# Accumulator start with block-diagonal weights, and reordered start-up loads, activation-table warm-up and index copies

A Trainium2 kernel in raw Bass, reviewed for correctness before it was run.

## The reference

~~~python
import numpy as np
import jax
import jax.numpy as jnp
def _softmax(x, axis=-1):
    return jax.nn.softmax(x, axis=axis)
def _gelu(x):
    return jax.nn.gelu(x, approximate=True)
def _silu(x):
    return jax.nn.silu(x)
def _sigmoid(x):
    return jax.nn.sigmoid(x)
def _layernorm(x, axis=-1, eps=1e-05):
    m = jnp.mean(x, axis=axis, keepdims=True)
    v = jnp.var(x, axis=axis, keepdims=True)
    return (x - m) / jnp.sqrt(v + eps)
def _scatter_add(tgt, idx, src, axis=0):
    return tgt.at[idx].add(src)
def _segment_sum(src, seg, n):
    return jax.ops.segment_sum(src, seg, n)
kernel_name = 'mk_gnn_preln_d2_gnn_r8_d22651'
def setup_inputs(seed: int=0):
    np.random.seed(seed)
    _w = jnp.asarray
    def _rec_inputs():
        import jax
        import jax.numpy as jnp
        _gk = jax.random.key(seed)
        x = -0.0005121 + 1.001 * jax.random.normal(jax.random.fold_in(_gk, 1), (6250, 64), jnp.float32)
        _s = jax.random.randint(jax.random.fold_in(_gk, 2), (100000,), 0, 6250, jnp.int32)
        _d = jax.random.randint(jax.random.fold_in(_gk, 3), (100000,), 0, 6250, jnp.int32)
        _loop = jnp.arange(6250, dtype=jnp.int32)
        src = jnp.concatenate([_s, _d, _loop])
        dst = jnp.concatenate([_d, _s, _loop])
        _o = jnp.argsort(dst, stable=True)
        src = src[_o]
        dst = dst[_o]
        edge_attr_16 = 0.000312547 + 1.00004 * jax.random.normal(jax.random.fold_in(_gk, 11), (206250, 16), jnp.float32)
        edge_attr_64 = -6.74381e-05 + 0.999835 * jax.random.normal(jax.random.fold_in(_gk, 12), (206250, 64), jnp.float32)
        return (x, src, dst, edge_attr_16, edge_attr_64)
    x, src, dst, edge_attr_16, edge_attr_64 = _rec_inputs()
    def _L0_gnn_setup():
        import jax, jax.numpy as jnp
        import numpy as np
        N_NODES = 6250
        N_EDGES = 125000
        IN_SIZE = 64
        OUT_SIZE = 64
        EDGE_DIM = 16
        BN_EPS = 1e-05
        GIN_EPS = 0.0
        key = jax.random.key(seed)
        ks = jax.random.split(key, 10)
        s = 1.0 / np.sqrt(IN_SIZE)
        return {'x': jax.random.normal(ks[0], (N_NODES, IN_SIZE), dtype=jnp.float32), 'edge_index': jax.random.randint(ks[1], (2, N_EDGES), 0, N_NODES, dtype=jnp.int64), 'edge_attr': jax.random.normal(ks[2], (N_EDGES, EDGE_DIM), dtype=jnp.float32), 'W_edge': jax.random.uniform(ks[3], (IN_SIZE, EDGE_DIM), jnp.float32, -s, s), 'b_edge': jnp.zeros((IN_SIZE,), jnp.float32), 'W1': jax.random.uniform(ks[4], (OUT_SIZE, IN_SIZE), jnp.float32, -s, s), 'b1': jnp.zeros((OUT_SIZE,), jnp.float32), 'gamma': jnp.ones((OUT_SIZE,), jnp.float32), 'beta': jnp.zeros((OUT_SIZE,), jnp.float32), 'W2': jax.random.uniform(ks[5], (OUT_SIZE, OUT_SIZE), jnp.float32, -1.0 / np.sqrt(OUT_SIZE), 1.0 / np.sqrt(OUT_SIZE)), 'b2': jnp.zeros((OUT_SIZE,), jnp.float32)}
    _L0_gnn_all = _L0_gnn_setup()
    _L0_gnn_in = {k: v for k, v in _L0_gnn_all.items() if k in ('W_edge', 'b_edge', 'W1', 'b1', 'gamma', 'beta', 'W2', 'b2')}
    del _L0_gnn_all
    def _L1_gnn_setup():
        import jax, jax.numpy as jnp
        import numpy as np
        N_NODES = 6250
        N_EDGES = 156250
        D_NODE = 64
        D_EDGE = 64
        M_OUT = 64
        U_OUT = 64
        key = jax.random.key(seed)
        k1, k2, k3, k4, k5, k6 = jax.random.split(key, 6)
        H = jax.random.normal(k1, (N_NODES, D_NODE), dtype=jnp.float32)
        Xe = jax.random.normal(k2, (N_EDGES, D_EDGE), dtype=jnp.float32)
        id_Xe = jax.random.randint(k3, (2, N_EDGES), 0, N_NODES, dtype=jnp.int64)
        M_W = jax.random.normal(k4, (M_OUT, D_NODE + D_EDGE), dtype=jnp.float32) * 0.05
        M_b = jnp.zeros((M_OUT,), dtype=jnp.float32)
        U_W = jax.random.normal(k5, (U_OUT, D_NODE + M_OUT), dtype=jnp.float32) * 0.05
        U_b = jnp.zeros((U_OUT,), dtype=jnp.float32)
        return {'H': H, 'Xe': Xe, 'id_Xe': id_Xe, 'M_W': M_W, 'M_b': M_b, 'U_W': U_W, 'U_b': U_b}
    _L1_gnn_all = _L1_gnn_setup()
    _L1_gnn_in = {k: v for k, v in _L1_gnn_all.items() if k in ('M_W', 'M_b', 'U_W', 'U_b')}
    del _L1_gnn_all
    return {'x': x, 'src': src, 'dst': dst, 'edge_attr_16': edge_attr_16, 'edge_attr_64': edge_attr_64, 'L0_gnn_W_edge': _L0_gnn_in['W_edge'], 'L0_gnn_b_edge': _L0_gnn_in['b_edge'], 'L0_gnn_W1': _L0_gnn_in['W1'], 'L0_gnn_b1': _L0_gnn_in['b1'], 'L0_gnn_gamma': _L0_gnn_in['gamma'], 'L0_gnn_beta': _L0_gnn_in['beta'], 'L0_gnn_W2': _L0_gnn_in['W2'], 'L0_gnn_b2': _L0_gnn_in['b2'], 'L1_gnn_M_W': _L1_gnn_in['M_W'], 'L1_gnn_M_b': _L1_gnn_in['M_b'], 'L1_gnn_U_W': _L1_gnn_in['U_W'], 'L1_gnn_U_b': _L1_gnn_in['U_b']}
def reference(x, src, dst, edge_attr_16, edge_attr_64, L0_gnn_W_edge, L0_gnn_b_edge, L0_gnn_W1, L0_gnn_b1, L0_gnn_gamma, L0_gnn_beta, L0_gnn_W2, L0_gnn_b2, L1_gnn_M_W, L1_gnn_M_b, L1_gnn_U_W, L1_gnn_U_b):
    import jax
    import jax.numpy as jnp
    def _L0_gnn_ref(x, edge_index, edge_attr, W_edge, b_edge, W1, b1, gamma, beta, W2, b2):
        import jax, jax.numpy as jnp
        import numpy as np
        N_NODES = 6250
        N_EDGES = 125000
        IN_SIZE = 64
        OUT_SIZE = 64
        EDGE_DIM = 16
        BN_EPS = 1e-05
        GIN_EPS = 0.0
        src = edge_index[0]
        dst = edge_index[1]
        ea = edge_attr @ W_edge.T + b_edge
        msg = jax.nn.relu(x[src] + ea)
        agg = jax.ops.segment_sum(msg, dst, num_segments=x.shape[0])
        h = (1.0 + GIN_EPS) * x + agg
        h = h @ W1.T + b1
        mean = jnp.mean(h, axis=0)
        var = jnp.var(h, axis=0)
        h = gamma * (h - mean) * jax.lax.rsqrt(var + BN_EPS) + beta
        h = jax.nn.relu(h)
        return h @ W2.T + b2
    def _L1_gnn_ref(H, Xe, id_Xe, M_W, M_b, U_W, U_b):
        import jax, jax.numpy as jnp
        import numpy as np
        N_NODES = 6250
        N_EDGES = 156250
        D_NODE = 64
        D_EDGE = 64
        M_OUT = 64
        U_OUT = 64
        features = H[id_Xe[0]]
        M_in = jnp.concatenate([features, Xe], axis=1)
        Y = jax.nn.relu(M_in @ M_W.T + M_b)
        Z = jax.ops.segment_sum(Y, id_Xe[1], num_segments=H.shape[0])
        U_in = jnp.concatenate([H, Z], axis=1)
        H_next = jax.nn.relu(U_in @ U_W.T + U_b)
        return H_next
    edge_index = jnp.stack([src, dst])
    h = jnp.maximum(_layernorm(x, axis=-1), 0.0)
    x = x + _L0_gnn_ref(h, edge_index, edge_attr_16, L0_gnn_W_edge, L0_gnn_b_edge, L0_gnn_W1, L0_gnn_b1, L0_gnn_gamma, L0_gnn_beta, L0_gnn_W2, L0_gnn_b2)
    h = jnp.maximum(_layernorm(x, axis=-1), 0.0)
    x = x + _L1_gnn_ref(h, edge_attr_64, edge_index, L1_gnn_M_W, L1_gnn_M_b, L1_gnn_U_W, L1_gnn_U_b)
    return x
_drawn_inputs = setup_inputs
def setup_inputs(seed=0):
    import zlib
    import numpy as np
    out = dict(_drawn_inputs(seed))
    spreads = {'L0_gnn_b_edge': (0.0, 0.417),
     'L0_gnn_b1': (0.0, 0.8),
     'L0_gnn_gamma': (1.0, 0.2),
     'L0_gnn_beta': (0.0, 0.329),
     'L0_gnn_b2': (0.0, 0.1),
     'L1_gnn_M_b': (0.0, 0.1),
     'L1_gnn_U_b': (0.0, 0.1)}
    factors = {}
    for name, (base, spread) in spreads.items():
        noise = np.random.default_rng([zlib.crc32(name.encode()), seed]).standard_normal(out[name].shape)
        drawn = base * np.exp(spread * noise) if base else spread * noise
        out[name] = jnp.asarray(drawn.astype(out[name].dtype))
    for name, factor in factors.items():
        out[name] = (out[name] * factor).astype(out[name].dtype)
    return out
~~~

## The kernel before

This version passed the check below.

~~~python
from contextlib import ExitStack
import numpy as np
import concourse.bass as bass
from concourse import mybir
F32 = mybir.dt.float32
I32 = mybir.dt.int32
ALU = mybir.AluOpType
ACT = mybir.ActivationFunctionType
AX_X = mybir.AxisListType.X
N = 6250
D = 64
EDGES = 206250
EDGE_DIM = (16, 64)
NODE_P = 125
NODE_COLS = N // NODE_P
P = 128
BATCH = 13
TILES = 1612
BATCHES = TILES // BATCH
PAIRS = BATCHES // 2
WINDOW = 64
PASSES = -(-N // WINDOW)
ACC_COLS = N + WINDOW + 6
GROUP = 8
GROUPS = [(j, min(GROUP, NODE_COLS - j)) for j in range(0, NODE_COLS, GROUP)]
NG = len(GROUPS)
COL_PAIRS = NODE_COLS // 2
START_GROUP = 4
START_GROUPS = [(q, min(START_GROUP, COL_PAIRS - q), h) for q in range(0, COL_PAIRS, START_GROUP) for h in range(2)]
STAT_CHUNK = 500
STAT_CHUNKS = [(c, min(STAT_CHUNK, N - c)) for c in range(0, N, STAT_CHUNK)]
LN_EPS = 1e-5
BN_EPS = 1e-5
assert NODE_P * NODE_COLS == N and TILES * P >= EDGES and BATCHES * BATCH == TILES and BATCHES % 2 == 0
assert BATCHES <= P
PARAMS = {}
PARAM_COLS = 0
for _name, _width in (("identity", P), ("iota", WINDOW), ("ones", P), ("w_edge", D), ("b_edge", D), ("b2", D), ("m_b", D), ("w1", D),
                      ("w2_twice", 2 * D), ("m_node_twice", 2 * D), ("m_edge", D), ("u_node", D), ("u_sum", D),
                      ("b1", 1), ("u_b", 1), ("gamma", 1), ("beta", 1), ("eps", 1)):
    PARAMS[_name] = slice(PARAM_COLS, PARAM_COLS + _width)
    PARAM_COLS += _width
class EdgeSems:
    def __init__(self, sem, layer):
        def pair(what):
            return [sem(f"{what}_l{layer}_s{s}") for s in range(2)]
        self.idx_ready = pair("idx_ready")
        self.gathers_begun = sem(f"gathers_begun_l{layer}")
        self.weighting_begun = sem(f"weighting_begun_l{layer}")
        self.pass_begun = sem(f"pass_begun_l{layer}")
        self.rows_landed = pair("rows_landed")
        self.attr_landed = pair("attr_landed")
        self.projected = pair("projected")
        self.added = pair("added")
        self.relu_done = pair("relu_done")
        self.onehot_done = pair("onehot_done")
        self.scattered = pair("scattered")
        self.window_copied = pair("window_copied")
        self.weighted = pair("weighted")
        self.accumulated = pair("accumulated")
def done(k):
    return k + 2
def freed(k):
    return k + 1
def build(nc, x, idx, dst, attr0, attr1, params, out):
    attrs = (attr0, attr1)
    table = [nc.dram_tensor(f"node_table_l{layer}", (N, D), F32, kind="Internal").ap() for layer in range(2)]
    with ExitStack() as ctx:
        def sb(name, shape, dt=F32):
            return ctx.enter_context(nc.sbuf_tensor(name, shape, dt))
        def ps(name, shape):
            return ctx.enter_context(nc.psum_tensor(name, shape, F32))
        def sem(name):
            return ctx.enter_context(nc.semaphore(name))
        par = sb("par", [P, PARAM_COLS])
        idx_all = sb("idx_all", [P, TILES + 2 * BATCH], I32)
        dst_int = sb("dst_int", [P, TILES], I32)
        rel = sb("rel", [P, TILES])
        idx_slot = sb("idx_slot", [P, 2, BATCH], I32)
        rows = sb("rows", [P, 2, BATCH * D])
        attr_buf = sb("attr_buf", [D, 2, BATCH * P])
        pre = sb("pre", [P, 2, BATCH * D])
        msg = sb("msg", [P, 2, BATCH * D])
        onehot = sb("onehot", [P, 2, BATCH, WINDOW])
        window = sb("window", [D, 2, WINDOW])
        acc = sb("acc", [D, ACC_COLS])
        zh = sb("zh", [2 * D, COL_PAIRS, NODE_P])
        hT = sb("hT", [2 * D, COL_PAIRS, NODE_P])
        xs = sb("xs", [NODE_P, NODE_COLS, D])
        xc = sb("xc", [NODE_P, NODE_COLS, D])
        sq = sb("sq", [NODE_P, NODE_COLS, D])
        ln_sum = sb("ln_sum", [NODE_P, NODE_COLS])
        ln_mean = sb("ln_mean", [NODE_P, NODE_COLS])
        ln_var = sb("ln_var", [NODE_P, NODE_COLS])
        ln_std = sb("ln_std", [NODE_P, NODE_COLS])
        ln_inv = sb("ln_inv", [NODE_P, NODE_COLS])
        ext = sb("ext", [P, 2, BATCHES])
        lohi = sb("lohi", [P, 4])
        base_row = sb("base_row", [1, BATCHES])
        base_int = sb("base_int", [1, BATCHES], I32)
        flags = sb("flags", [1, 4])
        flag_int = sb("flag_int", [1, 1], I32)
        bn = sb("bn", [D, len(STAT_CHUNKS), nc.vector.BN_STATS_DIM])
        bn_mv = sb("bn_mv", [D, nc.vector.BN_AGGR_DIM])
        bn_t = sb("bn_t", [D, 6])
        ps_edge = [ps(f"ps_edge{s}", [P, 1024]) for s in range(2)]
        ps_win = [ps(f"ps_win{s}", [P, 512]) for s in range(2)]
        ps_node = [ps(f"ps_node{s}", [P, 512]) for s in range(2)]
        acc_pairs = acc[:, 0:N].rearrange("f (p q h) -> f h q p", h=2, q=COL_PAIRS)
        acc_nodes = acc[:, 0:N].rearrange("f (p j) -> f j p", j=NODE_COLS)
        ps_post = ps_node[0][0:D, 0:WINDOW]
        iota = ps_node[1][:, 0:WINDOW]
        def prm(name, rows_n=P):
            return par[0:rows_n, PARAMS[name]]
        par_landed = sem("par_landed")
        x_landed = [sem(f"x_landed{g}") for g in range(NG)]
        dst_landed = sem("dst_landed")
        idx_landed = sem("idx_landed")
        range_v = sem("range_v")
        range_t = sem("range_t")
        windows_set = sem("windows_set")
        windows_ready = sem("windows_ready")
        def per_layer(what):
            return [sem(f"{what}_l{layer}") for layer in range(2)]
        summed = per_layer("summed")
        mean_done = per_layer("mean_done")
        centred = per_layer("centred")
        squared = per_layer("squared")
        var_done = per_layer("var_done")
        std_done = per_layer("std_done")
        inv_done = per_layer("inv_done")
        normed = per_layer("normed")
        turned = per_layer("turned")
        turn_copied = per_layer("turn_copied")
        rows_ready = per_layer("rows_ready")
        table_stored = per_layer("table_stored")
        start_mm = per_layer("start_mm")
        started = per_layer("started")
        sums_done = per_layer("sums_done")
        margin_set = sem("margin_set")
        pass_set = per_layer("pass_set")
        bn_stat = sem("bn_stat")
        bn_v = sem("bn_v")
        bn_std = sem("bn_std")
        bn_h = sem("bn_h")
        iota_set = sem("iota_set")
        b2_added = sem("b2_added")
        w2_done = sem("w2_done")
        x1_done = sem("x1_done")
        table_mm = sem("table_mm")
        u_turned = sem("u_turned")
        result_ready = sem("result_ready")
        out_stored = sem("out_stored")
        edge_sems = [EdgeSems(sem, layer) for layer in range(2)]
        block = ctx.enter_context(nc.Block())
        def spread(v, m):
            return v.unsqueeze(2).broadcast_to([NODE_P, m, D])
        def edge_passes(eng, one_pair, first_step=None, last_step=None):
            with eng.Fori(0, PAIRS) as k:
                one_pair(k, k)
            eng.wait_ge(windows_ready, 1)
            more = eng.value_load(flag_int[0:1, 0:1], min_val=0, max_val=1)
            with eng.If(more > 0):
                with eng.Fori(1, PASSES) as q:
                    if first_step is not None:
                        first_step(q)
                    with eng.Fori(0, PAIRS) as k:
                        one_pair(k, q * PAIRS + k)
                if last_step is not None:
                    last_step()
                eng.nop()
            with eng.Else():
                eng.nop()
            eng.nop()
        @block.sync
        def _(sp):
            for g, (j, m) in enumerate(GROUPS):
                sp.dma_start(xs[:, j:j + m, :], x[:, j:j + m, :]).then_inc(x_landed[g], 16)
            sp.dma_start(par[:, :], params).then_inc(par_landed, 16)
            sp.dma_start(dst_int[:, :], dst).then_inc(dst_landed, 16)
            sp.dma_start(idx_all[:, :], idx).then_inc(idx_landed, 16)
            for layer in range(2):
                e, kd = edge_sems[layer], EDGE_DIM[layer]
                rows_of = table[layer].rearrange("(p j) d -> p j d", j=NODE_COLS)
                for g, (j, m) in enumerate(GROUPS):
                    sp.wait_ge(rows_ready[layer], g + 1)
                    sp.dma_start(rows_of[:, j:j + m, :], sq[:, j:j + m, :]).then_inc(table_stored[layer], 16)
                def one_pair(k, n):
                    for s in range(2):
                        sp.wait_ge(e.projected[s], freed(n))
                        sp.dma_start(attr_buf[0:kd, s, :],
                                     attrs[layer][bass.ds(k * 2 + s, 1)].rearrange("a d e -> (a d) e"))\
                            .then_inc(e.attr_landed[s], 16)
                edge_passes(sp, one_pair)
            for g, (j, m) in enumerate(GROUPS):
                sp.wait_ge(result_ready, g + 1)
                sp.dma_start(out[:, j:j + m, :], xc[:, j:j + m, :]).then_inc(out_stored, 16)
            sp.wait_ge(out_stored, 16 * NG)
        @block.gpsimd
        def _(pool):
            pool.memset(acc[:, N:ACC_COLS], 0.0).then_inc(margin_set, 1)
            pool.wait_ge(margin_set, 1)
            def centre(layer, g):
                j, m = GROUPS[g]
                pool.wait_ge(mean_done[layer], g + 1)
                pool.tensor_tensor(xc[:, j:j + m, :], xs[:, j:j + m, :], spread(ln_mean[:, j:j + m], m),
                                   ALU.subtract).then_inc(centred[layer], 1)
            for step in range(NG + 1):
                if step < NG:
                    centre(0, step)
                if step >= 1:
                    j, m = GROUPS[step - 1]
                    pool.wait_ge(par_landed, 16)
                    pool.wait_ge(normed[0], step)
                    pool.tensor_tensor(sq[:, j:j + m, :], xc[:, j:j + m, :],
                                       prm("b_edge", NODE_P).unsqueeze(1).broadcast_to([NODE_P, m, D]), ALU.add)\
                        .then_inc(rows_ready[0], 1)
            for layer in range(2):
                e = edge_sems[layer]
                if layer == 1:
                    pool.wait_ge(turned[0], NG)
                    for g in range(NG):
                        centre(1, g)
                def one_pair(k, n):
                    for s in range(2):
                        pool.wait_ge(e.idx_ready[s], n + 1)
                        pool.wait_ge(e.added[s], freed(n))
                        pool.sem_inc(e.gathers_begun, 1)
                        for t in range(BATCH):
                            pool.indirect_dma_start(
                                out=rows[:, s, t * D:(t + 1) * D], out_offset=None, in_=table[layer],
                                in_offset=bass.IndirectOffsetOnAxis(ap=idx_slot[:, s, t:t + 1], axis=0),
                            ).then_inc(e.rows_landed[s], 16)
                pool.wait_ge(table_stored[layer], 16 * NG)
                edge_passes(pool, one_pair)
        @block.scalar
        def _(act):
            for e in edge_sems:
                for s in range(2):
                    act.sem_inc(e.relu_done[s], 1)
                    act.sem_inc(e.window_copied[s], 1)
            act.wait_ge(par_landed, 16)
            def square(layer, g):
                j, m = GROUPS[g]
                act.wait_ge(centred[layer], g + 1)
                act.activation(sq[:, j:j + m, :], xc[:, j:j + m, :], ACT.Square).then_inc(squared[layer], 1)
            def root(layer, g):
                j, m = GROUPS[g]
                act.wait_ge(var_done[layer], g + 1)
                act.activation(ln_std[:, j:j + m], ln_var[:, j:j + m], ACT.Sqrt,
                               bias=prm("eps", NODE_P), scale=1.0 / D).then_inc(std_done[layer], 1)
            def copy_turned(layer, g):
                j, m = GROUPS[g]
                act.wait_ge(turned[layer], g + 1)
                act.activation(hT[:, j // 2:(j + m) // 2, :],
                               ps_edge[g % 2][:, 0:512].rearrange("f (q p) -> f q p", p=P)[:, 0:m // 2, 0:NODE_P],
                               ACT.Copy).then_inc(turn_copied[layer], 1)
            def start_acc(layer):
                for c, (q, m, h) in enumerate(START_GROUPS):
                    act.wait_ge(start_mm[layer], c + 1)
                    act.activation(acc_pairs[:, h, q:q + m, :],
                                   ps_node[h][0:D, 0:m * NODE_P].rearrange("f (q p) -> f q p", p=NODE_P),
                                   ACT.Identity, bias=prm(("b1", "u_b")[layer], D)).then_inc(started[layer], 1)
            def edges(layer):
                e = edge_sems[layer]
                def one_pair(k, n):
                    for s in range(2):
                        act.wait_ge(e.added[s], done(n))
                        act.wait_ge(e.scattered[s], freed(n))
                        act.activation(msg[:, s, :], pre[:, s, :], ACT.Relu).then_inc(e.relu_done[s], 1)
                        act.wait_ge(e.scattered[s], done(n))
                        act.wait_ge(e.weighted[s], freed(n))
                        act.activation(window[:, s, :], ps_win[s][0:D, 0:WINDOW], ACT.Copy)\
                            .then_inc(e.window_copied[s], 1)
                edge_passes(act, one_pair)
            for step in range(NG + 1):
                if step >= 1:
                    root(0, step - 1)
                if step < NG:
                    square(0, step)
            for g in range(NG):
                copy_turned(0, g)
            start_acc(0)
            edges(0)
            act.wait_ge(bn_v, 1)
            act.activation(bn_t[:, 0:1], bn_mv[:, 1:2], ACT.Sqrt, bias=prm("eps", D)).then_inc(bn_std, 1)
            act.wait_ge(bn_v, 5)
            act.wait_ge(table_stored[0], 16 * NG)
            for step in range(-1, NG + 2):
                if step >= 2:
                    copy_turned(1, step - 2)
                if step + 1 < NG:
                    j, m = GROUPS[step + 1]
                    for h in range(2):
                        act.activation(zh[h * D:(h + 1) * D, j // 2:(j + m) // 2, :],
                                       acc_pairs[:, h, j // 2:(j + m) // 2, :], ACT.Relu,
                                       scale=bn_t[:, 2:3], bias=bn_t[:, 4:5]).then_inc(bn_h, 1)
                if 1 <= step <= NG:
                    root(1, step - 1)
                if 0 <= step < NG:
                    square(1, step)
            act.wait_ge(bn_h, 2 * NG)
            start_acc(1)
            edges(1)
        @block.tensor
        def _(pe):
            for e in edge_sems:
                for s in range(2):
                    pe.sem_inc(e.projected[s], 1)
                    pe.sem_inc(e.scattered[s], 1)
                    pe.sem_inc(e.weighted[s], 1)
            pe.wait_ge(par_landed, 16)
            def turn(layer, g):
                j, m = GROUPS[g]
                pe.wait_ge(normed[layer], g + 1)
                if g >= 2:
                    pe.wait_ge(turn_copied[layer], g - 1)
                for i in range(m // 2):
                    last = pe.transpose(ps_edge[g % 2][:, i * P:i * P + NODE_P],
                                        xc[:, j + 2 * i:j + 2 * i + 2, :].rearrange("p h d -> p (h d)"),
                                        prm("identity", NODE_P)[:, 0:NODE_P])
                last.then_inc(turned[layer], 1)
            def node_rows(to, features, weights, g):
                j, m = GROUPS[g]
                for i in range(m // 2):
                    last = pe.matmul(to[0:NODE_P, 2 * i * D:2 * (i + 1) * D], features[:, j // 2 + i, :],
                                     prm(weights), start=True, stop=True)
                return last
            def start_acc(layer):
                for c, (q, m, h) in enumerate(START_GROUPS):
                    if c >= 2:
                        pe.wait_ge(started[layer], c - 1)
                    pe.matmul(ps_node[h][0:D, 0:m * NODE_P],
                              par[h * D:(h + 1) * D, PARAMS[("w1", "u_node")[layer]]],
                              hT[h * D:(h + 1) * D, q:q + m, :], start=True, stop=True)\
                        .then_inc(start_mm[layer], 1)
                pe.wait_ge(started[layer], len(START_GROUPS))
            def edges(layer):
                e, kd = edge_sems[layer], EDGE_DIM[layer]
                weights = prm(("w_edge", "m_edge")[layer], kd)
                def one_pair(k, n):
                    for s in range(2):
                        pe.wait_ge(e.attr_landed[s], (n + 1) * 16)
                        pe.wait_ge(e.added[s], freed(n))
                        for t in range(BATCH):
                            last = pe.matmul(ps_edge[s][:, t * D:(t + 1) * D],
                                             attr_buf[0:kd, s, t * P:(t + 1) * P], weights,
                                             start=True, stop=True)
                        last.then_inc(e.projected[s], 1)
                        pe.wait_ge(e.relu_done[s], done(n))
                        pe.wait_ge(e.onehot_done[s], n + 1)
                        pe.wait_ge(e.window_copied[s], freed(n))
                        for t in range(BATCH):
                            last = pe.matmul(ps_win[s][0:D, 0:WINDOW], msg[:, s, t * D:(t + 1) * D],
                                             onehot[:, s, t, :], start=(t == 0), stop=(t == BATCH - 1))
                        last.then_inc(e.scattered[s], 1)
                        pe.wait_ge(e.window_copied[s], done(n))
                        pe.wait_ge(e.accumulated[1 - s], done(n) if s else freed(n))
                        pe.sem_inc(e.weighting_begun, 1)
                        pe.matmul(ps_post, prm(("w1", "u_sum")[layer], D), window[:, s, :],
                                  start=True, stop=True).then_inc(e.weighted[s], 1)
                edge_passes(pe, one_pair)
            for g in range(NG):
                turn(0, g)
            pe.wait_ge(range_v, 3)
            for i in range(2):
                last = pe.transpose(ps_win[0][0:BATCHES, P * i:P * i + P], ext[:, i, :], prm("identity"))
            last.then_inc(range_t, 1)
            pe.wait_ge(range_v, 6)
            for i in range(2):
                last = pe.transpose(ps_win[1][0:1, P * i:P * i + BATCHES], lohi[0:BATCHES, 2 * i:2 * i + 1],
                                    prm("identity", BATCHES)[:, 0:BATCHES])
            last.then_inc(range_t, 1)
            pe.wait_ge(range_v, 10)
            pe.matmul(ps_win[0][:, 0:BATCHES], prm("ones", 1), base_row[:, :], start=True, stop=True)\
                .then_inc(range_t, 1)
            pe.wait_ge(turn_copied[0], NG)
            start_acc(0)
            pe.wait_ge(windows_ready, 1)
            edges(0)
            pe.wait_ge(sums_done[0], 1)
            for step in range(-1, NG + 2):
                if step >= 2:
                    g = step - 2
                    turn(1, g)
                    pe.wait_ge(turn_copied[1], g + 1)
                    if g >= 2:
                        pe.wait_ge(rows_ready[1], g - 1)
                    node_rows(ps_win[g % 2], hT, "m_node_twice", g).then_inc(table_mm, 1)
                if step + 1 < NG:
                    g = step + 1
                    pe.wait_ge(bn_h, 2 * (g + 1))
                    if g >= 2:
                        pe.wait_ge(x1_done, g - 1)
                    node_rows(ps_node[g % 2], zh, "w2_twice", g).then_inc(w2_done, 1)
            pe.wait_ge(x1_done, NG)
            start_acc(1)
            pe.wait_ge(rows_ready[1], NG)
            edges(1)
            pe.wait_ge(sums_done[1], 1)
            for g, (j, m) in enumerate(GROUPS):
                if g >= 2:
                    pe.wait_ge(result_ready, g - 1)
                for i in range(m):
                    last = pe.transpose(ps_node[g % 2][0:NODE_P, i * D:(i + 1) * D], acc_nodes[:, j + i, :],
                                        prm("identity", D)[:, 0:D])
                last.then_inc(u_turned, 1)
        @block.vector
        def _(dve):
            for e in edge_sems:
                for s in range(2):
                    dve.sem_inc(e.added[s], 1)
                    dve.sem_inc(e.accumulated[s], 1)
            def mean(layer, g):
                j, m = GROUPS[g]
                dve.tensor_reduce(ln_sum[:, j:j + m], xs[:, j:j + m, :], AX_X, ALU.add).then_inc(summed[layer], 1)
                dve.wait_ge(summed[layer], g + 1)
                dve.tensor_scalar(ln_mean[:, j:j + m], ln_sum[:, j:j + m], 1.0 / D, None, ALU.mult)\
                    .then_inc(mean_done[layer], 1)
            def variance(layer, g):
                j, m = GROUPS[g]
                dve.wait_ge(squared[layer], g + 1)
                dve.tensor_reduce(ln_var[:, j:j + m], sq[:, j:j + m, :], AX_X, ALU.add).then_inc(var_done[layer], 1)
            def norm(layer, g):
                j, m = GROUPS[g]
                dve.wait_ge(std_done[layer], g + 1)
                dve.reciprocal(ln_inv[:, j:j + m], ln_std[:, j:j + m]).then_inc(inv_done[layer], 1)
                dve.wait_ge(inv_done[layer], g + 1)
                dve.scalar_tensor_tensor(out=xc[:, j:j + m, :], in0=xc[:, j:j + m, :], scalar=0.0,
                                         in1=spread(ln_inv[:, j:j + m], m), op0=ALU.max, op1=ALU.mult)\
                    .then_inc(normed[layer], 1)
            def window_starts():
                dve.wait_ge(dst_landed, 16)
                dve.tensor_copy(rel[:, :], dst_int[:, :]).then_inc(range_v, 1)
                for i, op in enumerate((ALU.min, ALU.max)):
                    dve.wait_ge(range_v, 1)
                    dve.tensor_reduce(ext[:, i, :], rel[:, :].rearrange("p (b t) -> p b t", t=BATCH), AX_X, op)\
                        .then_inc(range_v, 1)
                dve.wait_ge(range_t, 1)
                for i, op in enumerate((ALU.min, ALU.max)):
                    dve.tensor_reduce(lohi[0:BATCHES, i:i + 1], ps_win[0][0:BATCHES, P * i:P * i + P], AX_X, op)\
                        .then_inc(range_v, 1)
                dve.wait_ge(range_v, 5)
                dve.tensor_tensor(lohi[0:BATCHES, 2:3], lohi[0:BATCHES, 1:2], lohi[0:BATCHES, 0:1], ALU.subtract)\
                    .then_inc(range_v, 1)
                dve.wait_ge(range_t, 2)
                dve.tensor_reduce(flags[:, 0:1], ps_win[1][0:1, P:P + BATCHES], AX_X, ALU.max).then_inc(range_v, 1)
                dve.wait_ge(range_v, 7)
                dve.tensor_scalar(flags[:, 1:2], flags[:, 0:1], float(WINDOW), None, ALU.is_lt).then_inc(range_v, 1)
                dve.tensor_scalar(flags[:, 2:3], flags[:, 0:1], float(WINDOW), None, ALU.is_ge).then_inc(range_v, 1)
                dve.wait_ge(range_v, 8)
                dve.tensor_scalar(base_row[:, :], ps_win[1][0:1, 0:BATCHES], flags[:, 1:2], None, ALU.mult)\
                    .then_inc(range_v, 1)
                dve.wait_ge(range_v, 10)
                dve.tensor_copy(flag_int[:, :], flags[:, 2:3]).then_inc(windows_set, 1)
                dve.tensor_copy(base_int[:, :], base_row[:, :]).then_inc(windows_set, 1)
                dve.wait_ge(range_t, 3)
                dve.tensor_tensor(rel[:, :].rearrange("p (b t) -> p b t", t=BATCH),
                                  rel[:, :].rearrange("p (b t) -> p b t", t=BATCH),
                                  ps_win[0][:, 0:BATCHES].unsqueeze(2).broadcast_to([P, BATCHES, BATCH]),
                                  ALU.subtract).then_inc(windows_set, 1)
                dve.wait_ge(windows_set, 3)
                dve.sem_inc(windows_ready, 1)
            def set_iota(layer):
                dve.wait_ge(started[layer], len(START_GROUPS))
                dve.tensor_copy(iota, prm("iota")).then_inc(iota_set, 1)
                dve.wait_ge(iota_set, layer + 1)
            def copy_idx(layer, s, batch):
                dve.tensor_copy(idx_slot[:, s, :], idx_all[:, bass.ds(batch * BATCH, BATCH)])\
                    .then_inc(edge_sems[layer].idx_ready[s], 1)
            def edges(layer):
                e = edge_sems[layer]
                def one_pair(k, n):
                    for s in range(2):
                        batch = k * 2 + s
                        dve.wait_ge(e.scattered[s], freed(n))
                        dve.tensor_tensor(onehot[:, s, :, :],
                                          iota.unsqueeze(1).broadcast_to([P, BATCH, WINDOW]),
                                          rel[:, bass.ds(batch * BATCH, BATCH)].unsqueeze(2)
                                          .broadcast_to([P, BATCH, WINDOW]),
                                          ALU.is_equal).then_inc(e.onehot_done[s], 1)
                        dve.wait_ge(e.rows_landed[s], (n + 1) * 16 * BATCH)
                        dve.wait_ge(e.projected[s], done(n))
                        dve.wait_ge(e.relu_done[s], freed(n))
                        dve.tensor_tensor(pre[:, s, :], ps_edge[s][:, 0:BATCH * D], rows[:, s, :], ALU.add)\
                            .then_inc(e.added[s], 1)
                        copy_idx(layer, s, batch + 2)
                        start = dve.value_load(base_int[0:1, bass.ds(batch, 1)], min_val=0, max_val=N)
                        dve.wait_ge(e.weighted[s], done(n))
                        dve.wait_ge(e.accumulated[1 - s], done(n) if s else freed(n))
                        dve.tensor_tensor(acc[:, bass.ds(start, WINDOW)], acc[:, bass.ds(start, WINDOW)],
                                          ps_post, ALU.add).then_inc(e.accumulated[s], 1)
                def move_windows(by, at):
                    dve.tensor_scalar(rel[:, :], rel[:, :], -float(by), None, ALU.add).then_inc(pass_set[layer], 1)
                    dve.tensor_scalar(base_row[:, :], base_row[:, :], float(by), None, ALU.add)\
                        .then_inc(pass_set[layer], 1)
                    dve.wait_ge(pass_set[layer], at + 2)
                    dve.tensor_copy(base_int[:, :], base_row[:, :]).then_inc(pass_set[layer], 1)
                    dve.wait_ge(pass_set[layer], at + 3)
                    dve.sem_inc(e.pass_begun, 1)
                def next_pass(q):
                    dve.wait_ge(e.accumulated[1], q * PAIRS + 1)
                    move_windows(WINDOW, (q - 1) * 3)
                def first_pass_again():
                    dve.wait_ge(e.accumulated[1], PASSES * PAIRS + 1)
                    move_windows(-WINDOW * (PASSES - 1), (PASSES - 1) * 3)
                edge_passes(dve, one_pair, next_pass, first_pass_again)
            dve.wait_ge(idx_landed, 16)
            for s in range(2):
                copy_idx(0, s, s)
            for step in range(NG + 1):
                if step < NG:
                    dve.wait_ge(x_landed[step], 16)
                    mean(0, step)
                if step >= 1:
                    variance(0, step - 1)
                    norm(0, step - 1)
            window_starts()
            dve.wait_ge(centred[0], NG)
            dve.tensor_tensor(xs[:, :, :], xs[:, :, :],
                              prm("b2", NODE_P).unsqueeze(1).broadcast_to([NODE_P, NODE_COLS, D]), ALU.add)\
                .then_inc(b2_added, 1)
            dve.wait_ge(par_landed, 16)
            set_iota(0)
            dve.wait_ge(margin_set, 1)
            edges(0)
            dve.drain().then_inc(sums_done[0], 1)
            dve.wait_ge(sums_done[0], 1)
            for s in range(2):
                copy_idx(1, s, s)
            for c, (a, w) in enumerate(STAT_CHUNKS):
                dve.bn_stats(bn[:, c, :], acc[:, a:a + w]).then_inc(bn_stat, 1)
            dve.wait_ge(bn_stat, len(STAT_CHUNKS))
            dve.bn_aggr(bn_mv[:, :], bn[:, :, :]).then_inc(bn_v, 1)
            dve.wait_ge(bn_std, 1)
            dve.reciprocal(bn_t[:, 1:2], bn_t[:, 0:1]).then_inc(bn_v, 1)
            dve.wait_ge(bn_v, 2)
            dve.tensor_tensor(bn_t[:, 2:3], bn_t[:, 1:2], prm("gamma", D), ALU.mult).then_inc(bn_v, 1)
            dve.wait_ge(bn_v, 3)
            dve.tensor_tensor(bn_t[:, 3:4], bn_t[:, 2:3], bn_mv[:, 0:1], ALU.mult).then_inc(bn_v, 1)
            dve.wait_ge(bn_v, 4)
            dve.tensor_tensor(bn_t[:, 4:5], prm("beta", D), bn_t[:, 3:4], ALU.subtract).then_inc(bn_v, 1)
            for step in range(NG + 2):
                if step < NG:
                    j, m = GROUPS[step]
                    dve.wait_ge(b2_added, 1)
                    dve.wait_ge(w2_done, step + 1)
                    dve.tensor_tensor(xs[:, j:j + m, :], xs[:, j:j + m, :],
                                      ps_node[step % 2][0:NODE_P, 0:m * D].rearrange("p (j d) -> p j d", d=D),
                                      ALU.add).then_inc(x1_done, 1)
                    dve.wait_ge(x1_done, step + 1)
                    mean(1, step)
                if 1 <= step <= NG:
                    variance(1, step - 1)
                if step >= 2:
                    g = step - 2
                    j, m = GROUPS[g]
                    dve.wait_ge(table_mm, g + 1)
                    dve.tensor_tensor(sq[:, j:j + m, :],
                                      ps_win[g % 2][0:NODE_P, 0:m * D].rearrange("p (j d) -> p j d", d=D),
                                      prm("m_b", NODE_P).unsqueeze(1).broadcast_to([NODE_P, m, D]), ALU.add)\
                        .then_inc(rows_ready[1], 1)
                if 1 <= step <= NG:
                    norm(1, step - 1)
            set_iota(1)
            edges(1)
            dve.drain().then_inc(sums_done[1], 1)
            for g, (j, m) in enumerate(GROUPS):
                dve.wait_ge(u_turned, g + 1)
                dve.scalar_tensor_tensor(out=xc[:, j:j + m, :],
                                         in0=ps_node[g % 2][0:NODE_P, 0:m * D].rearrange("p (j d) -> p j d", d=D),
                                         scalar=0.0, in1=xs[:, j:j + m, :], op0=ALU.max, op1=ALU.add)\
                    .then_inc(result_ready, 1)
def laid_out(x, src, dst, edge_attr_16, edge_attr_64, L0_gnn_W_edge, L0_gnn_b_edge, L0_gnn_W1, L0_gnn_b1,
             L0_gnn_gamma, L0_gnn_beta, L0_gnn_W2, L0_gnn_b2, L1_gnn_M_W, L1_gnn_M_b, L1_gnn_U_W, L1_gnn_U_b):
    def tiles(a, fill):
        padded = np.full(TILES * P, fill, np.int32)
        padded[:EDGES] = a
        return padded.reshape(TILES, P).T
    def features(a):
        padded = np.zeros((TILES * P, a.shape[1]), np.float32)
        padded[:EDGES] = a
        return np.ascontiguousarray(padded.reshape(BATCHES, BATCH * P, -1).transpose(0, 2, 1))
    params = np.zeros((P, PARAM_COLS), np.float32)
    def put(name, block):
        params[:block.shape[0], PARAMS[name]] = block
    def twice(w):
        both = np.zeros((2 * D, 2 * D), np.float32)
        both[:D, :D] = both[D:, D:] = w
        return both
    put("identity", np.eye(P, dtype=np.float32))
    put("iota", np.tile(np.arange(WINDOW, dtype=np.float32), (P, 1)))
    put("ones", np.ones((1, P), np.float32))
    put("eps", np.full((P, 1), LN_EPS, np.float32))
    put("w_edge", L0_gnn_W_edge.T)
    put("b_edge", np.tile(L0_gnn_b_edge, (P, 1)))
    put("w1", np.tile(L0_gnn_W1.T, (2, 1)))
    put("w2_twice", twice(L0_gnn_W2.T))
    put("b2", np.tile(L0_gnn_b2, (P, 1)))
    put("m_node_twice", twice(L1_gnn_M_W[:, :D].T))
    put("m_b", np.tile(L1_gnn_M_b, (P, 1)))
    put("m_edge", L1_gnn_M_W[:, D:].T)
    put("u_node", np.tile(L1_gnn_U_W[:, :D].T, (2, 1)))
    put("u_b", L1_gnn_U_b[:, None])
    put("u_sum", L1_gnn_U_W[:, D:].T)
    put("b1", L0_gnn_b1[:, None])
    put("gamma", L0_gnn_gamma[:, None])
    put("beta", L0_gnn_beta[:, None])
    idx = tiles(src, 0)
    return {
        "x": np.ascontiguousarray(x).reshape(NODE_P, NODE_COLS, D),
        "idx": np.ascontiguousarray(np.concatenate([idx, idx[:, :2 * BATCH]], axis=1)),
        "dst": np.ascontiguousarray(tiles(dst, N)),
        "attr0": features(edge_attr_16),
        "attr1": features(edge_attr_64),
        "params": params,
    }
def kernel(**inputs):
    import concourse.bacc as bacc
    from concourse.bass_utils import run_bass_kernel_spmd
    arrays = laid_out(**{name: np.asarray(a) for name, a in inputs.items()})
    nc = bacc.Bacc("TRN2", target_bir_lowering=False, num_devices=1)
    ins = [nc.dram_tensor(name, a.shape, mybir.dt.from_np(a.dtype), kind="ExternalInput").ap()
           for name, a in arrays.items()]
    out = nc.dram_tensor("out", (NODE_P, NODE_COLS, D), F32, kind="ExternalOutput").ap()
    build(nc, *ins, out)
    result = run_bass_kernel_spmd(nc, [arrays], core_ids=[0])
    return result.results[0]["out"].reshape(N, D)
~~~

## The change

The node term that seeds the accumulator is now computed for both node halves at once. Block-diagonal `w1_twice` and `u_node_twice` weights turn the 14 matmuls with 64×64 weights into 7 full 128×128 ones, and ScalarE evacuates each half with its own copy of the bias. The parameter, destination and index loads move to the ScalarE queue so that they are issued alongside the node loads on the sync queue. A tiny `Sqrt` on a spare cell brings in the activation table while those loads are in flight, and VectorE defers its index wait until after the first layernorm.

~~~diff
--- before.py
+++ after.py
@@ -25,19 +25,19 @@
 GROUPS = [(j, min(GROUP, NODE_COLS - j)) for j in range(0, NODE_COLS, GROUP)]
 NG = len(GROUPS)
 COL_PAIRS = NODE_COLS // 2
 START_GROUP = 4
-START_GROUPS = [(q, min(START_GROUP, COL_PAIRS - q), h) for q in range(0, COL_PAIRS, START_GROUP) for h in range(2)]
+START_GROUPS = [(q, min(START_GROUP, COL_PAIRS - q)) for q in range(0, COL_PAIRS, START_GROUP)]
 STAT_CHUNK = 500
 STAT_CHUNKS = [(c, min(STAT_CHUNK, N - c)) for c in range(0, N, STAT_CHUNK)]
 LN_EPS = 1e-5
 BN_EPS = 1e-5
 assert NODE_P * NODE_COLS == N and TILES * P >= EDGES and BATCHES * BATCH == TILES and BATCHES % 2 == 0
 assert BATCHES <= P
 PARAMS = {}
 PARAM_COLS = 0
-for _name, _width in (("identity", P), ("iota", WINDOW), ("ones", P), ("w_edge", D), ("b_edge", D), ("b2", D), ("m_b", D), ("w1", D),
-                      ("w2_twice", 2 * D), ("m_node_twice", 2 * D), ("m_edge", D), ("u_node", D), ("u_sum", D),
+for _name, _width in (("identity", P), ("iota", WINDOW), ("ones", P), ("w_edge", D), ("b_edge", D), ("b2", D), ("m_b", D), ("w1_twice", 2 * D),
+                      ("w2_twice", 2 * D), ("m_node_twice", 2 * D), ("m_edge", D), ("u_node_twice", 2 * D), ("u_sum", D),
                       ("b1", 1), ("u_b", 1), ("gamma", 1), ("beta", 1), ("eps", 1)):
     PARAMS[_name] = slice(PARAM_COLS, PARAM_COLS + _width)
     PARAM_COLS += _width
 class EdgeSems:
@@ -97,8 +97,9 @@
         ext = sb("ext", [P, 2, BATCHES])
         lohi = sb("lohi", [P, 4])
         base_row = sb("base_row", [1, BATCHES])
         base_int = sb("base_int", [1, BATCHES], I32)
+        spare = sb("spare", [1, 2])
         flags = sb("flags", [1, 4])
         flag_int = sb("flag_int", [1, 1], I32)
         bn = sb("bn", [D, len(STAT_CHUNKS), nc.vector.BN_STATS_DIM])
         bn_mv = sb("bn_mv", [D, nc.vector.BN_AGGR_DIM])
@@ -142,8 +143,9 @@
         bn_stat = sem("bn_stat")
         bn_v = sem("bn_v")
         bn_std = sem("bn_std")
         bn_h = sem("bn_h")
+        spare_set = sem("spare_set")
         iota_set = sem("iota_set")
         b2_added = sem("b2_added")
         w2_done = sem("w2_done")
         x1_done = sem("x1_done")
@@ -175,11 +177,8 @@
         @block.sync
         def _(sp):
             for g, (j, m) in enumerate(GROUPS):
                 sp.dma_start(xs[:, j:j + m, :], x[:, j:j + m, :]).then_inc(x_landed[g], 16)
-            sp.dma_start(par[:, :], params).then_inc(par_landed, 16)
-            sp.dma_start(dst_int[:, :], dst).then_inc(dst_landed, 16)
-            sp.dma_start(idx_all[:, :], idx).then_inc(idx_landed, 16)
             for layer in range(2):
                 e, kd = edge_sems[layer], EDGE_DIM[layer]
                 rows_of = table[layer].rearrange("(p j) d -> p j d", j=NODE_COLS)
                 for g, (j, m) in enumerate(GROUPS):
@@ -238,8 +237,13 @@
             for e in edge_sems:
                 for s in range(2):
                     act.sem_inc(e.relu_done[s], 1)
                     act.sem_inc(e.window_copied[s], 1)
+            act.dma_start(par[:, :], params).then_inc(par_landed, 16)
+            act.dma_start(dst_int[:, :], dst).then_inc(dst_landed, 16)
+            act.dma_start(idx_all[:, :], idx).then_inc(idx_landed, 16)
+            act.wait_ge(spare_set, 1)
+            act.activation(spare[:, 1:2], spare[:, 0:1], ACT.Sqrt)
             act.wait_ge(par_landed, 16)
             def square(layer, g):
                 j, m = GROUPS[g]
                 act.wait_ge(centred[layer], g + 1)
@@ -255,13 +259,16 @@
                 act.activation(hT[:, j // 2:(j + m) // 2, :],
                                ps_edge[g % 2][:, 0:512].rearrange("f (q p) -> f q p", p=P)[:, 0:m // 2, 0:NODE_P],
                                ACT.Copy).then_inc(turn_copied[layer], 1)
             def start_acc(layer):
-                for c, (q, m, h) in enumerate(START_GROUPS):
+                for c, (q, m) in enumerate(START_GROUPS):
                     act.wait_ge(start_mm[layer], c + 1)
-                    act.activation(acc_pairs[:, h, q:q + m, :],
-                                   ps_node[h][0:D, 0:m * NODE_P].rearrange("f (q p) -> f q p", p=NODE_P),
-                                   ACT.Identity, bias=prm(("b1", "u_b")[layer], D)).then_inc(started[layer], 1)
+                    for h in range(2):
+                        half = slice(h * D, (h + 1) * D)
+                        act.activation(acc_pairs[:, h, q:q + m, :],
+                                       ps_node[c % 2][half, 0:m * NODE_P].rearrange("f (q p) -> f q p", p=NODE_P),
+                                       ACT.Identity, bias=par[half, PARAMS[("b1", "u_b")[layer]]])\
+                            .then_inc(started[layer], 1)
             def edges(layer):
                 e = edge_sems[layer]
                 def one_pair(k, n):
                     for s in range(2):
@@ -326,16 +333,14 @@
                     last = pe.matmul(to[0:NODE_P, 2 * i * D:2 * (i + 1) * D], features[:, j // 2 + i, :],
                                      prm(weights), start=True, stop=True)
                 return last
             def start_acc(layer):
-                for c, (q, m, h) in enumerate(START_GROUPS):
+                for c, (q, m) in enumerate(START_GROUPS):
                     if c >= 2:
-                        pe.wait_ge(started[layer], c - 1)
-                    pe.matmul(ps_node[h][0:D, 0:m * NODE_P],
-                              par[h * D:(h + 1) * D, PARAMS[("w1", "u_node")[layer]]],
-                              hT[h * D:(h + 1) * D, q:q + m, :], start=True, stop=True)\
-                        .then_inc(start_mm[layer], 1)
-                pe.wait_ge(started[layer], len(START_GROUPS))
+                        pe.wait_ge(started[layer], 2 * (c - 1))
+                    pe.matmul(ps_node[c % 2][:, 0:m * NODE_P], prm(("w1_twice", "u_node_twice")[layer]),
+                              hT[:, q:q + m, :], start=True, stop=True).then_inc(start_mm[layer], 1)
+                pe.wait_ge(started[layer], 2 * len(START_GROUPS))
             def edges(layer):
                 e, kd = edge_sems[layer], EDGE_DIM[layer]
                 weights = prm(("w_edge", "m_edge")[layer], kd)
                 def one_pair(k, n):
@@ -356,9 +361,9 @@
                         last.then_inc(e.scattered[s], 1)
                         pe.wait_ge(e.window_copied[s], done(n))
                         pe.wait_ge(e.accumulated[1 - s], done(n) if s else freed(n))
                         pe.sem_inc(e.weighting_begun, 1)
-                        pe.matmul(ps_post, prm(("w1", "u_sum")[layer], D), window[:, s, :],
+                        pe.matmul(ps_post, prm(("w1_twice", "u_sum")[layer], D)[:, 0:D], window[:, s, :],
                                   start=True, stop=True).then_inc(e.weighted[s], 1)
                 edge_passes(pe, one_pair)
             for g in range(NG):
                 turn(0, g)
@@ -461,9 +466,9 @@
                                   ALU.subtract).then_inc(windows_set, 1)
                 dve.wait_ge(windows_set, 3)
                 dve.sem_inc(windows_ready, 1)
             def set_iota(layer):
-                dve.wait_ge(started[layer], len(START_GROUPS))
+                dve.wait_ge(started[layer], 2 * len(START_GROUPS))
                 dve.tensor_copy(iota, prm("iota")).then_inc(iota_set, 1)
                 dve.wait_ge(iota_set, layer + 1)
             def copy_idx(layer, s, batch):
                 dve.tensor_copy(idx_slot[:, s, :], idx_all[:, bass.ds(batch * BATCH, BATCH)])\
@@ -504,18 +509,19 @@
                 def first_pass_again():
                     dve.wait_ge(e.accumulated[1], PASSES * PAIRS + 1)
                     move_windows(-WINDOW * (PASSES - 1), (PASSES - 1) * 3)
                 edge_passes(dve, one_pair, next_pass, first_pass_again)
-            dve.wait_ge(idx_landed, 16)
-            for s in range(2):
-                copy_idx(0, s, s)
+            dve.memset(spare[:, 0:1], 0.0).then_inc(spare_set, 1)
             for step in range(NG + 1):
                 if step < NG:
                     dve.wait_ge(x_landed[step], 16)
                     mean(0, step)
                 if step >= 1:
                     variance(0, step - 1)
                     norm(0, step - 1)
+            dve.wait_ge(idx_landed, 16)
+            for s in range(2):
+                copy_idx(0, s, s)
             window_starts()
             dve.wait_ge(centred[0], NG)
             dve.tensor_tensor(xs[:, :, :], xs[:, :, :],
                               prm("b2", NODE_P).unsqueeze(1).broadcast_to([NODE_P, NODE_COLS, D]), ALU.add)\
@@ -593,18 +599,18 @@
     put("ones", np.ones((1, P), np.float32))
     put("eps", np.full((P, 1), LN_EPS, np.float32))
     put("w_edge", L0_gnn_W_edge.T)
     put("b_edge", np.tile(L0_gnn_b_edge, (P, 1)))
-    put("w1", np.tile(L0_gnn_W1.T, (2, 1)))
+    put("w1_twice", twice(L0_gnn_W1.T))
     put("w2_twice", twice(L0_gnn_W2.T))
     put("b2", np.tile(L0_gnn_b2, (P, 1)))
     put("m_node_twice", twice(L1_gnn_M_W[:, :D].T))
     put("m_b", np.tile(L1_gnn_M_b, (P, 1)))
     put("m_edge", L1_gnn_M_W[:, D:].T)
-    put("u_node", np.tile(L1_gnn_U_W[:, :D].T, (2, 1)))
-    put("u_b", L1_gnn_U_b[:, None])
+    put("u_node_twice", twice(L1_gnn_U_W[:, :D].T))
+    put("u_b", np.tile(L1_gnn_U_b, 2)[:, None])
     put("u_sum", L1_gnn_U_W[:, D:].T)
-    put("b1", L0_gnn_b1[:, None])
+    put("b1", np.tile(L0_gnn_b1, 2)[:, None])
     put("gamma", L0_gnn_gamma[:, None])
     put("beta", L0_gnn_beta[:, None])
     idx = tiles(src, 0)
     return {
~~~

## The check

The check is the build for the chip, then a run in the instruction-level simulator with its race detector on. The run must end, and the outputs must be finite and agree with the reference within bounds. The ways it can end:

A. it passes
B. a data race: two accesses to the same memory (SBUF, PSUM or DRAM) that nothing orders, a PSUM bank conflict among them
C. a semaphore race: a wait that different increments can meet, or an increment or clear that is not ordered with a wait and can change what the wait sees
D. deadlock or hang: instructions wait on each other for ever, whether the build finds the cycle, the simulator stops, or the run times out
E. NaN or inf turns up in an output or on the way
F. wrong values: finite, but they differ from the reference by more than the check allows
G. a read of memory that was never written or still holds another tile's data, or an access out of bounds
H. the build refuses the kernel: no space, an operand or instruction that the hardware rules do not allow, or a check of the builder such as low-precision accumulation
I. the chip stops the program with an error

## The review, before the run

**Start matmul, algebra and shapes.** `twice(L0_gnn_W1.T)` puts W1.T in both diagonal blocks. `hT` holds feature `h*64+d` on its partitions, because `turn` transposes `"p h d -> p (h d)"`. Output partition `h*64+d'` is therefore W1 applied to half h, and the off-diagonal zeros meet only finite data. `copy_turned` writes all 25 column pairs on 128 partitions before `pe.wait_ge(turn_copied[0], NG)`. In layer 1, PE waits on `turn_copied[1]` for each group. The moving width is at most 4·125 = 500 fp32, which fits one bank.

**Evacuation.** For h=1, ScalarE reads PSUM partitions 64–127 and writes `acc` on 0–63. The parent already shifts partitions the other way when writing `zh[h * D:(h + 1) * D]`. The bias `par[half, ...]` starts on the same partition as the input, and `np.tile(L0_gnn_b1, 2)[:, None]` fills both halves; `u_b` is treated the same way. The h=0 and h=1 writes interleave in `acc` but touch distinct elements.

**`started` counts (least trusted place).** There are 7 groups (q = 0, 4, …, 24), and each gives two increments, all from ScalarE in order.
- Trip c reuses `ps_node[c % 2]`, last read by trip c−2. Those reads are complete at 2·(c−2+1) = 2·(c−1), which is exactly `pe.wait_ge(started[layer], 2 * (c - 1))`.
- The final waits in PE and in `set_iota` are both 14, equal to the increments made. `ps_post` (bank 0) and `iota` (bank 1) are therefore reused only after the last read.
- `start_mm` gives 7 increments against waits of `c + 1`, at most 7.
- Trips 0 and 1 have no wait. In layer 0 nothing used the banks earlier. In layer 1 `pe.wait_ge(x1_done, NG)` covers the last VectorE reads of both.
- ScalarE reads one bank while PE may write only the other, so there is no collision.

**Other users of the renamed parameters.** The post-scatter matmul takes `prm(("w1_twice", "u_sum")[layer], D)[:, 0:D]`, the top-left W1.T block. For `u_sum` the slice is the whole thing. No use of `w1` or `u_node` remains.

**Moved loads.** Each of `par_landed`, `dst_landed` and `idx_landed` still has one DMA adding 16. The Trainium skill's DMA page places plain loads from the ScalarE queue on the same hardware path as those from sync. VectorE reads `prm("b2")` before its own `wait_ge(par_landed, 16)`. That read is still ordered: ScalarE waits on `par_landed` before any `root`, and VectorE's `norm` waited on `std_done[0]`. Pool and PE have their own `par_landed` waits.

**Index copies.** `wait_ge(idx_landed, 16)` still precedes the first `copy_idx`. Pool's first gather waits on `idx_ready[s]`, so the later copy only delays it. The layernorm loop that now precedes the copy needs Pool's `centre`, ScalarE and x, none of which wait on an index.

**Spare cell.** VectorE's memset of column 0 comes before any of its waits, and ScalarE waits on `spare_set`. The `Sqrt` of 0 is 0, and column 1 is never read. The default bias form is already used by `ACT.Square`.

**Deadlock.** ScalarE blocks first on `spare_set`, which VectorE sets unconditionally, then on its own parameter load. PE passes `range_t` 3 before `start_acc(0)`. VectorE finishes `window_starts` before waiting for `started` 14. No cycle appears.

**Space.** `par` grows from 1093 to 1221 columns. The sum over all SBUF tensors is about 157 kB per partition, against about 208 KiB usable. PSUM stays at 8 banks. Semaphores come to about 110.

**Numerics.** The products are the same fp32 ones, with added exact zeros.

Chances: A 0.93, B 0.02, C 0.01, D 0.01, E 0.005, F 0.01, G 0.005, H 0.01, I 0.00.

Forecast: A

## The result

The version passed the check.

## Which parts matter

Each of these was run through the same check:

- the change without its part at lines 179 to 263 (from `sp.dma_start(par[:, :], params).then_inc(par_landed, 16)`) of the kernel before: was refused by the build ("ValueError: not enough values to unpack (expected 3, got 2) /   line 627, in kernel: build(nc, *ins, out) /   line 238, in build: @block.scalar")
- the change without its part at lines 330 to 360 (from `for c, (q, m, h) in enumerate(START_GROUPS):`) of the kernel before: was refused by the build ("ValueError: not enough values to unpack (expected 3, got 2) /   line 634, in kernel: build(nc, *ins, out) /   line 312, in build: @block.tensor")
- the change without its part at lines 465 to 510 (from `dve.wait_ge(started[layer], len(START_GROUPS))`) of the kernel before: deadlocked ("DeadlockException: Deadlock detected! / simulate(): machine quiescent with 36 timeline(s) still parked — deadlock: /   core 0 I-1067: parked on DeviceAcquire { device: Engine { engine: PE, component: WAIT_STAGE }, role: OTHER, parts: DeviceParts { mask: 65535, mode: 0 } }")

## Why

The pass rests on ordering lines that can be counted out. Of the runs with a part left out, one bears on a synchronisation edge. The other two only show that the pieces belong together.

**PSUM reuse in the start.** `START_GROUPS` now has 7 entries, and each gives two `started` increments, one per half. PE's trip c writes `ps_node[c % 2]`, last read by trip c−2, whose second read brings the count to 2·(c−1). That is exactly `pe.wait_ge(started[layer], 2 * (c - 1))`. With the old `c - 1`, trip 2 would start after one increment, while ScalarE could still be reading partitions 64–127 of that bank (not run).

**Handing the banks to the edge loop.** PE and `set_iota` both wait for `2 * len(START_GROUPS)`, which is 14. Left at 7, VectorE could write `iota` into `ps_node[1]` after only the first half of trip 3, whose second half lies in that bank, and trip 5 would overwrite it (not run).

**Values.** `twice` places the weights so that output partition h·64+d' uses only half h. The tiled biases pair with `bias=par[half, ...]`. Untiled, rows 64–127 of those columns would be zeros from `np.zeros`, and half the node columns would lose their bias (not run). The edge matmul keeps the top-left block by `[:, 0:D]`.

**Moved loads.** Each load still adds 16 to its own semaphore. VectorE reads `b2` before its own `par_landed` wait, but its `norm` has already waited on `std_done[0]`, which ScalarE raises only after waiting for the parameters. Gathers wait on `idx_ready[s]`, so copying the indices later only delays them.

**Warm-up edge.** In ScalarE's program the three loads come before `act.wait_ge(spare_set, 1)`, and that wait before the first `square` and `root`. In VectorE's program the memset that raises `spare_set` stands before the layernorm loop. The omitted part at lines 465 to 510 covers that memset, and the run deadlocked.

The code accounts for it as follows. ScalarE never gets past its wait. VectorE waits for `squared[0]` in `variance(0, 0)`, a signal that comes after ScalarE's wait. PE waits for `normed[0]` in its first `turn`. The printed message shows only a parked PE wait stage, so the link to `spare_set` is read from the code. The stall comes before `set_iota`, so this run does not test the 7-against-14 count that lies in the same part.

**The build refusals.** Both "expected 3, got 2" errors come from an old three-way unpack over the new two-element groups. They say nothing about ordering or values.

**Not settled.** No run isolates the `started` counts, the bias tiling or the weight slice. A `b1` error common to all nodes would largely cancel in the mean subtraction, so the check says little about the value of `b1` itself. `u_b`, which goes through the same line, has no such cancellation. No timing is shown, so neither is the gain the change aims for.

## On a chip

The simulator pass does not show whether the warm-up `Sqrt` and the moved loads save time on a chip; nothing shown measures that. The Trainium skill's page "ScalarE: Activation LUTs" gives `sqrt` a loose generation budget and advises checking its error, so the layernorm and batch-norm roots deserve a comparison on a chip.

## The review in hindsight

The forecast was right. The deciding step was counting `started`: two increments in each of 7 groups, reuse of a bank at 2·(c−1), and 14 at both final waits. It named this as the least trusted place and closed it with lines of code.

It also followed the early `b2` read through `std_done[0]` back to ScalarE's `par_landed` wait instead of stopping at the late `wait_ge(par_landed, 16)`. On the warm-up it noted that VectorE's memset comes before any of its waits. The deadlock with the part holding the memset left out fits that reading.

Its totals for parameter columns, SBUF, PSUM banks and semaphores agree with the declarations. No real flaw stands out. It could have added that the mean subtraction hides a `b1` error shared by all nodes, which limits what a pass proves about that parameter.

## What to carry to other kernels

When one loop trip starts to signal twice, recount every wait on that semaphore: the reuse wait inside the loop and each final wait on other engines. When a new wait is put at the head of an engine's program, check that its producer runs before anything that depends on that engine; here, leaving out the part with the producer ended in a deadlock. When the shape of a shared schedule list changes, change every engine that unpacks it, and do not count on the build to find a leftover: here an old three-way unpack was refused, while a leftover count need not be.
